# A change to a kernel

A Trainium2 kernel in Tile for eight cores. Each change is traced through the code before it is run; then its result is given, and at the end why.

## The inputs

From the reference program:

~~~python
kernel_name = 'mk_adaln_ffn_d1_seqx_r4_2280d0'
~~~

The reference program's inputs, by name, type and shape, before any split over the cores:

~~~text
x: bfloat16 [64, 64, 512]
cond_2048: bfloat16 [64, 512]
L0_cond_coupling: bfloat16 [512, 512]
L0_cond_bias: bfloat16 [512]
L0_ffn_gate_w: bfloat16 [8, 512]
L0_ffn_gate_bias: bfloat16 [8]
L0_ffn_shared_gw: bfloat16 [1408, 512]
L0_ffn_shared_dw: bfloat16 [512, 704]
L0_ffn_up_w: bfloat16 [8, 704, 512]
L0_ffn_down_w: bfloat16 [8, 512, 352]
~~~

## The kernel

This version passes the check below.

~~~python
import concourse.bass as bass
from concourse import mybir
from concourse.masks import make_identity
F32 = mybir.dt.float32
BF = mybir.dt.bfloat16
U32 = mybir.dt.uint32
AF = mybir.ActivationFunctionType
OP = mybir.AluOpType
DT, EPS, ALPHA, BETA, CL = 0.01, 0.08, 0.7, 0.8, 20.0
T = 64
GROUPS = [16, 16, 16, 12, 4]
ALL = [list(range(8))]
def input_shard_spec():
    c = ("core_a", "core_b", "hbm")
    return {"x": (c, None, None), "cond_2048": (c, None)}
def kernel(tc, ins, outs):
    nc = tc.nc
    V, S, G, PE = nc.vector, nc.scalar, nc.gpsimd, nc.tensor
    x, cond, out = ins["x"], ins["cond_2048"], outs[0]
    H = DT
    cs = [H / 2, H / 2, H, H / 6]
    a1, a2 = H / 2 * EPS, H * EPS
    with tc.sbuf_pool(name="const", bufs=1) as cp, tc.sbuf_pool(name="wk", bufs=3) as wk, \
         tc.sbuf_pool(name="fw", bufs=3) as fw, tc.sbuf_pool(name="grp", bufs=2) as gp, \
         tc.psum_pool(name="ps", bufs=1) as pp, tc.psum_pool(name="gu", bufs=2) as pgu, \
         tc.psum_pool(name="acc", bufs=1) as pacc, tc.psum_pool(name="misc", bufs=2) as pm:
        CT = cp.tile([128, 4, 512], BF, name="CT")
        nc.sync.dma_start_transpose(out=CT[:], in_=ins["L0_cond_coupling"][:, :])
        XT = cp.tile([128, 4, 512], BF, name="XT")
        nc.sync.dma_start_transpose(out=XT[:], in_=x[:, :, :].rearrange("b t n -> (b t) n"))
        cb = cp.tile([8, 512], BF, name="cb")
        nc.scalar.dma_start(out=cb[:], in_=cond[:, :])
        bb = cp.tile([4, 128], BF, name="bb")
        nc.scalar.dma_start(out=bb[:], in_=ins["L0_cond_bias"].rearrange("(a b) -> a b", b=128))
        gwb = cp.tile([8, 512], BF, name="gwb")
        nc.scalar.dma_start(out=gwb[:], in_=ins["L0_ffn_gate_w"][:, :])
        gbias = cp.tile([128, 8], BF, name="gbias")
        nc.gpsimd.dma_start(out=gbias[:], in_=ins["L0_ffn_gate_bias"].rearrange("(o e) -> o e", o=1).to_broadcast([128, 8]))
        SGT = cp.tile([128, 4, 1408], BF, name="SGT")
        nc.sync.dma_start_transpose(out=SGT[:], in_=ins["L0_ffn_shared_gw"][:, :])
        UPT = [cp.tile([128, 4, 704], BF, name=f"UPT{e}") for e in range(8)]
        DNT = [cp.tile([128, 3, 512], BF, name=f"DNT{e}") for e in range(8)]
        for e in range(8):
            nc.sync.dma_start_transpose(out=UPT[e][:], in_=ins["L0_ffn_up_w"][e, :, :])
            for j in range(3):
                w = 128 if j < 2 else 96
                if j < 2:
                    nc.sync.dma_start_transpose(out=DNT[e][:, j:j + 1, :], in_=ins["L0_ffn_down_w"][e, :, j * 128:j * 128 + 128])
        SDT = cp.tile([128, 6, 512], BF, name="SDT")
        for j in range(5):
            nc.sync.dma_start_transpose(out=SDT[:, j:j + 1, :], in_=ins["L0_ffn_shared_dw"][:, j * 128:j * 128 + 128])
        identf = cp.tile([128, 128], F32, name="identf")
        make_identity(nc, identf[:])
        identb = cp.tile([128, 128], BF, name="identb")
        V.tensor_copy(identb[:], identf[:])
        rag = cp.tile([128, 8, 4, 96], BF, name="rag")
        for e in range(8):
            nc.scalar.dma_start(out=rag[:, e, :, :], in_=ins["L0_ffn_down_w"][e, :, 256:352].rearrange("(a p) h -> p a h", p=128))
        rags = cp.tile([128, 4, 64], BF, name="rags")
        nc.scalar.dma_start(out=rags[:], in_=ins["L0_ffn_shared_dw"][:, 640:704].rearrange("(a p) h -> p a h", p=128))
        cbf = cp.tile([8, 512], F32, name="cbf")
        V.tensor_copy(cbf[:], cb[:])
        bbf = cp.tile([4, 128], F32, name="bbf")
        V.tensor_copy(bbf[:], bb[:])
        gwf = cp.tile([8, 512], F32, name="gwf")
        V.tensor_copy(gwf[:], gwb[:])
        gbf = cp.tile([128, 8], F32, name="gbf")
        V.tensor_copy(gbf[:], gbias[:])
        ps0 = pm.tile([128, 512], F32, name="mps")
        for k in range(4):
            PE.transpose(ps0[:, k * 8:k * 8 + 8], cbf[:, k * 128:(k + 1) * 128], identf[:8, :8])
        q = cp.tile([128, 4, 8], F32, name="q0")
        V.tensor_copy(q[:], ps0[:, 0:32].rearrange("p (a b) -> p a b", a=4))
        ps1 = pm.tile([128, 512], F32, name="mps")
        PE.transpose(ps1[:, 0:4], bbf[:, :], identf[:4, :4])
        biasT = cp.tile([128, 4], F32, name="biasT")
        V.tensor_copy(biasT[:], ps1[:, 0:4])
        ps2 = pm.tile([128, 512], F32, name="mps")
        for k in range(4):
            PE.transpose(ps2[:, k * 8:k * 8 + 8], gwf[:, k * 128:(k + 1) * 128], identf[:8, :8])
        GWT = cp.tile([128, 4, 8], F32, name="GWT")
        V.tensor_copy(GWT[:], ps2[:, 0:32].rearrange("p (a b) -> p a b", a=4))
        DR = cp.tile([128, T, 4, 8], F32, name="DR")
        for k in range(4):
            G.tensor_scalar(DR[:, :, k, :].rearrange("p t b -> p b t"), XT[:, k, :].rearrange("p (b t) -> p b t", t=T), biasT[:, k:k + 1], None, OP.add)
        iota8i = cp.tile([128, 8], mybir.dt.int32, name="iota8i")
        G.iota(iota8i[:], pattern=[[1, 8]], base=0, channel_multiplier=0)
        iota8 = cp.tile([128, 8], F32, name="iota8")
        V.tensor_copy(iota8[:], iota8i[:])
        for e in range(8):
            psr = pm.tile([128, 512], BF, name="mps")
            for a in range(4):
                PE.transpose(psr[:96, a * 128:(a + 1) * 128], rag[:, e, a, :], identb[:])
            nc.any.tensor_copy(DNT[e][:96, 2, :], psr[:96, :])
        psr = pm.tile([128, 512], BF, name="mps")
        for a in range(4):
            PE.transpose(psr[:64, a * 128:(a + 1) * 128], rags[:, a, :], identb[:])
        nc.any.tensor_copy(SDT[:64, 5, :], psr[:64, :])
        p = q
        QF = None
        def sh(name, dt=F32, pool=wk):
            return pool.tile([128, 4, 8], dt, name=name)
        def stt(o, i0, sc, i1, op0=OP.mult, op1=OP.add):
            V.scalar_tensor_tensor(o[:], i0[:], sc, i1[:], op0, op1)
        def pool_axpy(dst, a, sc, b):
            t_ = sh("ptmp")
            G.tensor_scalar(t_[:], a[:], sc, None, OP.mult)
            G.tensor_tensor(dst[:], t_[:], b[:], OP.add)
        def step(t, q, p, qdst):
            d = DR[:, t, :, :]
            g = sh("g")
            G.tensor_tensor(g[:], d, p[:], OP.subtract)
            D1 = sh("D1")
            pool_axpy(D1, g, H / 2, q)
            w = sh("w")
            wt = sh("wt")
            G.tensor_scalar(wt[:], p[:], -BETA, ALPHA, OP.mult, OP.add)
            G.tensor_tensor(w[:], wt[:], q[:], OP.add)
            ps_ = [p]
            qs = [q]
            Ds = [D1]
            for s in range(4):
                qc = qs[s]
                th = sh("th", BF)
                S.activation(th[:], qc[:], AF.Tanh)
                ic = [pp.tile([128, n, 8], F32, name=f"ic{i}") for i, n in enumerate((1, 1, 2))]
                ch = [(0, 1), (1, 2), (2, 4)]
                for i, (lo, hi) in enumerate(ch):
                    for m in range(lo, hi):
                        for k in range(4):
                            PE.matmul(ic[i][:, m - lo, :], CT[:, k, m * 128:(m + 1) * 128], th[:, k, :], start=(k == 0), stop=(k == 3))
                u = sh("u")
                stt(u, qc, -1.0 / 3, qc, OP.mult, OP.mult)
                v = sh("v")
                stt(v, u, 1.0, qc, OP.add, OP.mult)
                A = sh("A")
                if s < 3:
                    stt(A, v, cs[s], Ds[s])
                else:
                    stt(A, v, cs[s], E)
                qn = sh("qn")
                for i, (lo, hi) in enumerate(ch):
                    V.scalar_tensor_tensor(qn[:, lo:hi, :], ic[i][:], cs[s], A[:, lo:hi, :], OP.mult, OP.add)
                if s < 3:
                    pn = sh(f"p{s + 2}")
                    pool_axpy(pn, w, a1 if s < 2 else a2, p)
                    gg = sh("gg")
                    G.tensor_tensor(gg[:], d, pn[:], OP.subtract)
                    ps_.append(pn)
                    if s < 2:
                        D = sh("D")
                        pool_axpy(D, gg, cs[s + 1], q)
                        Ds.append(D)
                    else:
                        e1 = sh("e1")
                        pool_axpy(e1, qs[2], 2.0, qs[1])
                        e2 = sh("e2")
                        G.tensor_tensor(e2[:], e1[:], q[:], OP.subtract)
                        e3 = sh("e3")
                        G.tensor_tensor(e3[:], e2[:], qn[:], OP.add)
                        e4 = sh("e4")
                        G.tensor_scalar(e4[:], gg[:], H / 6, None, OP.mult)
                        E = sh("E")
                        pool_axpy(E, e3, 1.0 / 3, e4)
                    w = sh("w")
                    wt = sh("wt")
                    G.tensor_scalar(wt[:], pn[:], -BETA, ALPHA, OP.mult, OP.add)
                    G.tensor_tensor(w[:], wt[:], qn[:], OP.add)
                qs.append(qn)
            f1 = sh("f1")
            pool_axpy(f1, ps_[2], 2.0, ps_[1])
            f2 = sh("f2")
            G.tensor_tensor(f2[:], f1[:], ps_[3][:], OP.add)
            f3 = sh("f3")
            G.tensor_tensor(f3[:], f2[:], p[:], OP.subtract)
            f4 = sh("f4")
            G.tensor_scalar(f4[:], w[:], H / 6 * EPS, None, OP.mult)
            f5 = sh("f5")
            pool_axpy(f5, f3, 1.0 / 3, f4)
            pnext = sh("pnext")
            G.tensor_scalar(pnext[:], f5[:], CL, -CL, OP.min, OP.max)
            V.tensor_scalar(qdst[:], qs[4][:], CL, -CL, OP.min, OP.max)
            return pnext
        every_out = out[:, :, :].rearrange("(r b) t n -> t b r n", b=8)
        xtok = x[:, :, :].rearrange("b t n -> t b n")
        def ffn(t0, ts, QF):
            n = ts * 8
            xn = gp.tile([128, 512], BF, name="xn")
            for i in range(ts):
                nc.scalar.dma_start(out=xn[i * 8:i * 8 + 8, :], in_=x[:, t0 + i, :])
            QB = gp.tile([128, 4, 128], BF, name="QB")
            G.tensor_copy(QB[:, :, :n], QF[:, :, :n])
            lg = pm.tile([128, 512], F32, name="mps")
            for k in range(4):
                PE.matmul(lg[:n, 0:8], QF[:, k, :n], GWT[:, k, :], start=(k == 0), stop=(k == 3))
            ex = gp.tile([128, 8], F32, name="ex")
            S.activation(ex[:n], lg[:n, 0:8], AF.Exp, scale=-1.0)
            ex1 = gp.tile([128, 8], F32, name="ex1")
            V.tensor_scalar(ex1[:n], ex[:n], 1.0, None, OP.add)
            sc = gp.tile([128, 8], F32, name="sc")
            V.reciprocal(sc[:n], ex1[:n])
            sb = gp.tile([128, 8], F32, name="sb")
            V.tensor_tensor(sb[:n], sc[:n], gbf[:n], OP.add)
            mx = gp.tile([128, 8], F32, name="mx")
            V.max(mx[:n], sb[:n])
            mi = gp.tile([128, 8], U32, name="mi")
            V.max_index(mi[:n], mx[:n], sb[:n])
            mif = gp.tile([128, 2], F32, name="mif")
            V.tensor_copy(mif[:n], mi[:n, 0:2])
            o1 = gp.tile([128, 8], F32, name="o1")
            V.scalar_tensor_tensor(o1[:n], iota8[:n], mif[:n, 0:1], sc[:n], OP.is_equal, OP.mult)
            o2 = gp.tile([128, 8], F32, name="o2")
            V.scalar_tensor_tensor(o2[:n], iota8[:n], mif[:n, 1:2], sc[:n], OP.is_equal, OP.mult)
            wsum = gp.tile([128, 1], F32, name="wsum")
            ws = gp.tile([128, 8], F32, name="ws")
            V.tensor_tensor(ws[:n], o1[:n], o2[:n], OP.add)
            V.reduce_sum(wsum[:n], ws[:n], axis=mybir.AxisListType.X)
            wr = gp.tile([128, 1], F32, name="wr")
            V.reciprocal(wr[:n], wsum[:n])
            we = gp.tile([128, 8], BF, name="we")
            V.tensor_scalar(we[:n], ws[:n], wr[:n, 0:1], None, OP.mult)
            WE = gp.tile([128, 8, 128], BF, name="WE")
            for hf in range(2):
                wps = pm.tile([128, 512], F32, name="mps")
                for e in range(4):
                    ee = hf * 4 + e
                    PE.matmul(wps[:, e * 128:e * 128 + n], we[:n, ee:ee + 1].to_broadcast([n, 128]), identb[:n, :n], start=True, stop=True)
                S.activation(WE[:, hf * 4:hf * 4 + 4, :n], wps[:].rearrange("p (a b) -> p a b", a=4)[:, :, :n], AF.Copy)
            acc = pacc.tile([128, 512], F32, name="acc")
            jobs = []
            for j in range(6):
                w = 128 if j < 5 else 64
                jobs.append((SGT, 704 + j * 128, j * 128, w, SDT[:w, j, :], None))
            for e in range(8):
                for j in range(3):
                    w = 128 if j < 2 else 96
                    jobs.append((UPT[e], j * 128, 352 + j * 128, w, DNT[e][:w, j, :], e))
            for i, (W, go, uo, w, dn, e) in enumerate(jobs):
                gu = pgu.tile([128, 2, 128], F32, name="gu")
                for hf, o in ((0, go), (1, uo)):
                    for k in range(4):
                        PE.matmul(gu[:w, hf, :n], W[:, k, o:o + w], QB[:, k, :n], start=(k == 0), stop=(k == 3))
                tg = fw.tile([128, 128], F32, name="tg")
                S.activation(tg[:w, :n], gu[:w, 0, :n], AF.Tanh, scale=0.5)
                z = fw.tile([128, 128], F32, name="z")
                V.scalar_tensor_tensor(z[:w, :n], tg[:w, :n], 1.0, gu[:w, 0, :n], OP.add, OP.mult)
                h = fw.tile([128, 128], BF, name="h")
                V.scalar_tensor_tensor(h[:w, :n], z[:w, :n], 0.5, gu[:w, 1, :n], OP.mult, OP.mult)
                if e is not None:
                    h2 = fw.tile([128, 128], BF, name="h2")
                    G.tensor_tensor(h2[:w, :n], h[:w, :n], WE[:w, e, :n], OP.mult)
                    h = h2
                PE.matmul(acc[:n, :], h[:w, :n], dn, start=(i == 0), stop=(i == len(jobs) - 1))
            res = gp.tile([128, 512], BF, name="res")
            V.tensor_tensor(res[:n], acc[:n], xn[:n], OP.add)
            every = gp.tile([128, 8, 512], BF, name="every")
            with tc.collective(replica_groups=ALL, shared_outs=[every[:n]], sems=1) as cc:
                (recv,) = cc.sems
                inc = cc.remote_dma_broadcast_einops(every[:n], res[:n], remote_sem=recv, repeat="R p f -> S p R f")
                cc.wait_inc(recv, inc, acquire=[every[:n]])
            for i in range(ts):
                nc.sync.dma_start(out=every_out[t0 + i], in_=every[i * 8:i * 8 + 8, :, :])
        t0 = 0
        pend = None
        for ts in GROUPS:
            QF = gp.tile([128, 4, 128], F32, name="QF", bufs=3)
            for t in range(t0, t0 + ts):
                qdst = QF[:, :, (t - t0) * 8:(t - t0) * 8 + 8]
                p = step(t, q, p, qdst)
                q = qdst
            if pend:
                ffn(*pend)
            pend = (t0, ts, QF)
            t0 += ts
        ffn(*pend)
~~~

## The check

Each version is built for the chip and then run in the instruction-level simulator with its race detector on. The run must end, and the outputs must be finite and agree with the reference within bounds. A version can fail by a data race, a semaphore race, a deadlock, NaN or inf, wrong values, a read of memory that it has not written, or a refusal by the build. The simulator fills memory that was never written with NaN and refuses most reads of bytes that still belong to an earlier tile. Tile gives a tile its slot at its first write; tiles of one tag take their slots in the order in which the code first writes them, while other ready work may be reordered; a deadlock over slots is found when the kernel is built.

## Change 1, to the kernel above

~~~diff
--- before.py
+++ after.py
@@ -1,3 +1,4 @@
+import numpy as np
 import concourse.bass as bass
 from concourse import mybir
 from concourse.masks import make_identity
@@ -6,24 +7,60 @@
 U32 = mybir.dt.uint32
 AF = mybir.ActivationFunctionType
 OP = mybir.AluOpType
-DT, EPS, ALPHA, BETA, CL = 0.01, 0.08, 0.7, 0.8, 20.0
+ET = mybir.EngineType
+H, EPS, ALPHA, BETA, CL = 0.01, 0.08, 0.7, 0.8, 20.0
+SHIFT = ALPHA / BETA
 T = 64
 GROUPS = [16, 16, 16, 12, 4]
 ALL = [list(range(8))]
+CS = [H / 2, H / 2, H, H / 6]
+def linear_forms():
+    e = np.eye(6)
+    d, p, q, q2, q3, q4 = e
+    a1, a2 = H / 2 * EPS, H * EPS
+    p2 = p + a1 * (q - BETA * p)
+    p3 = p + a1 * (q2 - BETA * p2)
+    p4 = p + a2 * (q3 - BETA * p3)
+    g1 = H / 2 * (d - p)
+    d2 = q + H / 2 * (d - p2)
+    d3 = q + H * (d - p3)
+    en = (q2 + 2 * q3 - q) / 3 + H / 6 * (d - p4)
+    pn = (p2 + 2 * p3 + p4 - p) / 3 + a2 / 6 * (q4 - BETA * p4)
+    return np.stack([g1, d2, d3, en, pn])
+LF = linear_forms()
+KU = [-c / 3 for c in CS]
+KV = [CS[0] + 1.0, CS[1], CS[2], CS[3] + 1.0 / 3]
 def input_shard_spec():
     c = ("core_a", "core_b", "hbm")
     return {"x": (c, None, None), "cond_2048": (c, None)}
+class Tasks:
+    def __init__(self):
+        self.q = {"pe": [], "act": [], "dve": [], "pool": []}
+        self.now = 0
+    def add(self, eng, cost, fn, deps=()):
+        t = {"cost": cost, "fn": fn, "deps": list(deps), "at": None}
+        self.q[eng].append(t)
+        return t
+    def run(self, eng, budget):
+        Q = self.q[eng]
+        while Q and Q[0]["cost"] <= budget and all(d["at"] is not None and d["at"] < self.now for d in Q[0]["deps"]):
+            t = Q.pop(0)
+            t["fn"]()
+            t["at"] = self.now
+            budget -= t["cost"]
+    def flush(self):
+        while any(self.q.values()):
+            self.now += 1
+            for e in ("pe", "act", "dve", "pool"):
+                self.run(e, 2000)
 def kernel(tc, ins, outs):
     nc = tc.nc
     V, S, G, PE = nc.vector, nc.scalar, nc.gpsimd, nc.tensor
     x, cond, out = ins["x"], ins["cond_2048"], outs[0]
-    H = DT
-    cs = [H / 2, H / 2, H, H / 6]
-    a1, a2 = H / 2 * EPS, H * EPS
     with tc.sbuf_pool(name="const", bufs=1) as cp, tc.sbuf_pool(name="wk", bufs=3) as wk, \
-         tc.sbuf_pool(name="fw", bufs=3) as fw, tc.sbuf_pool(name="grp", bufs=2) as gp, \
-         tc.psum_pool(name="ps", bufs=1) as pp, tc.psum_pool(name="gu", bufs=2) as pgu, \
-         tc.psum_pool(name="acc", bufs=1) as pacc, tc.psum_pool(name="misc", bufs=2) as pm:
+         tc.sbuf_pool(name="fw", bufs=4) as fw, tc.sbuf_pool(name="grp", bufs=2) as gp, \
+         tc.psum_pool(name="ps", bufs=1) as pp, tc.psum_pool(name="gu", bufs=3) as pgu, \
+         tc.psum_pool(name="acc", bufs=1) as pacc, tc.psum_pool(name="misc", bufs=1) as pm:
         CT = cp.tile([128, 4, 512], BF, name="CT")
         nc.sync.dma_start_transpose(out=CT[:], in_=ins["L0_cond_coupling"][:, :])
         XT = cp.tile([128, 4, 512], BF, name="XT")
@@ -38,17 +75,15 @@
         nc.gpsimd.dma_start(out=gbias[:], in_=ins["L0_ffn_gate_bias"].rearrange("(o e) -> o e", o=1).to_broadcast([128, 8]))
         SGT = cp.tile([128, 4, 1408], BF, name="SGT")
         nc.sync.dma_start_transpose(out=SGT[:], in_=ins["L0_ffn_shared_gw"][:, :])
+        SDT = cp.tile([128, 6, 512], BF, name="SDT")
+        for j in range(5):
+            nc.sync.dma_start_transpose(out=SDT[:, j:j + 1, :], in_=ins["L0_ffn_shared_dw"][:, j * 128:j * 128 + 128])
         UPT = [cp.tile([128, 4, 704], BF, name=f"UPT{e}") for e in range(8)]
         DNT = [cp.tile([128, 3, 512], BF, name=f"DNT{e}") for e in range(8)]
         for e in range(8):
             nc.sync.dma_start_transpose(out=UPT[e][:], in_=ins["L0_ffn_up_w"][e, :, :])
-            for j in range(3):
-                w = 128 if j < 2 else 96
-                if j < 2:
-                    nc.sync.dma_start_transpose(out=DNT[e][:, j:j + 1, :], in_=ins["L0_ffn_down_w"][e, :, j * 128:j * 128 + 128])
-        SDT = cp.tile([128, 6, 512], BF, name="SDT")
-        for j in range(5):
-            nc.sync.dma_start_transpose(out=SDT[:, j:j + 1, :], in_=ins["L0_ffn_shared_dw"][:, j * 128:j * 128 + 128])
+            for j in range(2):
+                nc.sync.dma_start_transpose(out=DNT[e][:, j:j + 1, :], in_=ins["L0_ffn_down_w"][e, :, j * 128:j * 128 + 128])
         identf = cp.tile([128, 128], F32, name="identf")
         make_identity(nc, identf[:])
         identb = cp.tile([128, 128], BF, name="identb")
@@ -66,167 +101,121 @@
         V.tensor_copy(gwf[:], gwb[:])
         gbf = cp.tile([128, 8], F32, name="gbf")
         V.tensor_copy(gbf[:], gbias[:])
-        ps0 = pm.tile([128, 512], F32, name="mps")
+        mps = pm.tile([128, 512], F32, name="mps")
         for k in range(4):
-            PE.transpose(ps0[:, k * 8:k * 8 + 8], cbf[:, k * 128:(k + 1) * 128], identf[:8, :8])
-        q = cp.tile([128, 4, 8], F32, name="q0")
-        V.tensor_copy(q[:], ps0[:, 0:32].rearrange("p (a b) -> p a b", a=4))
-        ps1 = pm.tile([128, 512], F32, name="mps")
-        PE.transpose(ps1[:, 0:4], bbf[:, :], identf[:4, :4])
-        biasT = cp.tile([128, 4], F32, name="biasT")
-        V.tensor_copy(biasT[:], ps1[:, 0:4])
-        ps2 = pm.tile([128, 512], F32, name="mps")
+            PE.transpose(mps[:, k * 8:k * 8 + 8], cbf[:, k * 128:(k + 1) * 128], identf[:8, :8])
+        PE.transpose(mps[:, 32:36], bbf[:, :], identf[:4, :4])
         for k in range(4):
-            PE.transpose(ps2[:, k * 8:k * 8 + 8], gwf[:, k * 128:(k + 1) * 128], identf[:8, :8])
+            PE.transpose(mps[:, 64 + k * 8:72 + k * 8], gwf[:, k * 128:(k + 1) * 128], identf[:8, :8])
+        qraw0 = cp.tile([128, 4, 8], F32, name="qraw0")
+        V.tensor_copy(qraw0[:], mps[:, 0:32].rearrange("p (a b) -> p a b", a=4))
+        p0 = cp.tile([128, 32], F32, name="p0")
+        V.tensor_scalar(p0[:], mps[:, 0:32], -SHIFT, None, OP.add)
+        biasS = cp.tile([128, 4], F32, name="biasS")
+        V.tensor_scalar(biasS[:], mps[:, 32:36], -SHIFT, None, OP.add)
         GWT = cp.tile([128, 4, 8], F32, name="GWT")
-        V.tensor_copy(GWT[:], ps2[:, 0:32].rearrange("p (a b) -> p a b", a=4))
-        DR = cp.tile([128, T, 4, 8], F32, name="DR")
-        for k in range(4):
-            G.tensor_scalar(DR[:, :, k, :].rearrange("p t b -> p b t"), XT[:, k, :].rearrange("p (b t) -> p b t", t=T), biasT[:, k:k + 1], None, OP.add)
+        V.tensor_copy(GWT[:], mps[:, 64:96].rearrange("p (a b) -> p a b", a=4))
+        Q3 = [cp.tile([128, 4, 8, 4], F32, name=f"Q3_{i}") for i in range(6)]
+        for t_ in Q3:
+            V.memset(t_[:], 0.0)
+        DL = [cp.tile([128, 5, 32, 4], F32, name=f"DL{i}") for i in range(2)]
+        for t_ in DL:
+            G.memset(t_[:], 0.0)
+            for s in range(4):
+                G.memset(t_[:, s, :, 0:1], KU[s])
+                G.memset(t_[:, s, :, 2:3], KV[s])
+        CO = {}
+        for nm, col in (("p", 1), ("q", 2), ("q2", 3), ("q3", 4)):
+            CO[nm] = cp.tile([128, 5, 32], F32, name=f"co_{nm}")
+            for s in range(5):
+                V.memset(CO[nm][:, s, :], float(LF[s, col]))
+        DD = cp.tile([128, T, 5, 32], F32, name="DD")
+        G.memset(DD[:, :, 4, :], 0.0)
+        for s in range(4):
+            for k in range(4):
+                eng = (V, G)[k % 2]
+                eng.tensor_scalar(DD[:, :, s, k * 8:k * 8 + 8].rearrange("p t b -> p b t"), XT[:, k, :].rearrange("p (b t) -> p b t", t=T),
+                                  biasS[:, k:k + 1], float(LF[s, 0]), OP.add, OP.mult)
         iota8i = cp.tile([128, 8], mybir.dt.int32, name="iota8i")
         G.iota(iota8i[:], pattern=[[1, 8]], base=0, channel_multiplier=0)
         iota8 = cp.tile([128, 8], F32, name="iota8")
         V.tensor_copy(iota8[:], iota8i[:])
-        for e in range(8):
-            psr = pm.tile([128, 512], BF, name="mps")
-            for a in range(4):
-                PE.transpose(psr[:96, a * 128:(a + 1) * 128], rag[:, e, a, :], identb[:])
-            nc.any.tensor_copy(DNT[e][:96, 2, :], psr[:96, :])
-        psr = pm.tile([128, 512], BF, name="mps")
-        for a in range(4):
-            PE.transpose(psr[:64, a * 128:(a + 1) * 128], rags[:, a, :], identb[:])
-        nc.any.tensor_copy(SDT[:64, 5, :], psr[:64, :])
-        p = q
-        QF = None
-        def sh(name, dt=F32, pool=wk):
-            return pool.tile([128, 4, 8], dt, name=name)
-        def stt(o, i0, sc, i1, op0=OP.mult, op1=OP.add):
-            V.scalar_tensor_tensor(o[:], i0[:], sc, i1[:], op0, op1)
-        def pool_axpy(dst, a, sc, b):
-            t_ = sh("ptmp")
-            G.tensor_scalar(t_[:], a[:], sc, None, OP.mult)
-            G.tensor_tensor(dst[:], t_[:], b[:], OP.add)
-        def step(t, q, p, qdst):
-            d = DR[:, t, :, :]
-            g = sh("g")
-            G.tensor_tensor(g[:], d, p[:], OP.subtract)
-            D1 = sh("D1")
-            pool_axpy(D1, g, H / 2, q)
-            w = sh("w")
-            wt = sh("wt")
-            G.tensor_scalar(wt[:], p[:], -BETA, ALPHA, OP.mult, OP.add)
-            G.tensor_tensor(w[:], wt[:], q[:], OP.add)
-            ps_ = [p]
-            qs = [q]
-            Ds = [D1]
-            for s in range(4):
-                qc = qs[s]
-                th = sh("th", BF)
-                S.activation(th[:], qc[:], AF.Tanh)
-                ic = [pp.tile([128, n, 8], F32, name=f"ic{i}") for i, n in enumerate((1, 1, 2))]
-                ch = [(0, 1), (1, 2), (2, 4)]
-                for i, (lo, hi) in enumerate(ch):
-                    for m in range(lo, hi):
-                        for k in range(4):
-                            PE.matmul(ic[i][:, m - lo, :], CT[:, k, m * 128:(m + 1) * 128], th[:, k, :], start=(k == 0), stop=(k == 3))
-                u = sh("u")
-                stt(u, qc, -1.0 / 3, qc, OP.mult, OP.mult)
-                v = sh("v")
-                stt(v, u, 1.0, qc, OP.add, OP.mult)
-                A = sh("A")
-                if s < 3:
-                    stt(A, v, cs[s], Ds[s])
-                else:
-                    stt(A, v, cs[s], E)
-                qn = sh("qn")
-                for i, (lo, hi) in enumerate(ch):
-                    V.scalar_tensor_tensor(qn[:, lo:hi, :], ic[i][:], cs[s], A[:, lo:hi, :], OP.mult, OP.add)
-                if s < 3:
-                    pn = sh(f"p{s + 2}")
-                    pool_axpy(pn, w, a1 if s < 2 else a2, p)
-                    gg = sh("gg")
-                    G.tensor_tensor(gg[:], d, pn[:], OP.subtract)
-                    ps_.append(pn)
-                    if s < 2:
-                        D = sh("D")
-                        pool_axpy(D, gg, cs[s + 1], q)
-                        Ds.append(D)
-                    else:
-                        e1 = sh("e1")
-                        pool_axpy(e1, qs[2], 2.0, qs[1])
-                        e2 = sh("e2")
-                        G.tensor_tensor(e2[:], e1[:], q[:], OP.subtract)
-                        e3 = sh("e3")
-                        G.tensor_tensor(e3[:], e2[:], qn[:], OP.add)
-                        e4 = sh("e4")
-                        G.tensor_scalar(e4[:], gg[:], H / 6, None, OP.mult)
-                        E = sh("E")
-                        pool_axpy(E, e3, 1.0 / 3, e4)
-                    w = sh("w")
-                    wt = sh("wt")
-                    G.tensor_scalar(wt[:], pn[:], -BETA, ALPHA, OP.mult, OP.add)
-                    G.tensor_tensor(w[:], wt[:], qn[:], OP.add)
-                qs.append(qn)
-            f1 = sh("f1")
-            pool_axpy(f1, ps_[2], 2.0, ps_[1])
-            f2 = sh("f2")
-            G.tensor_tensor(f2[:], f1[:], ps_[3][:], OP.add)
-            f3 = sh("f3")
-            G.tensor_tensor(f3[:], f2[:], p[:], OP.subtract)
-            f4 = sh("f4")
-            G.tensor_scalar(f4[:], w[:], H / 6 * EPS, None, OP.mult)
-            f5 = sh("f5")
-            pool_axpy(f5, f3, 1.0 / 3, f4)
-            pnext = sh("pnext")
-            G.tensor_scalar(pnext[:], f5[:], CL, -CL, OP.min, OP.max)
-            V.tensor_scalar(qdst[:], qs[4][:], CL, -CL, OP.min, OP.max)
-            return pnext
         every_out = out[:, :, :].rearrange("(r b) t n -> t b r n", b=8)
-        xtok = x[:, :, :].rearrange("b t n -> t b n")
+        TK = Tasks()
+        def weight_tasks():
+            for e in range(9):
+                psr = {}
+                w = 96 if e < 8 else 64
+                def tr(e=e, psr=psr, w=w):
+                    psr["t"] = pm.tile([128, 512], BF, name="mps")
+                    for a in range(4):
+                        src = rag[:, e, a, :] if e < 8 else rags[:, a, :]
+                        PE.transpose(psr["t"][:w, a * 128:(a + 1) * 128], src, identb[:])
+                def ev(e=e, psr=psr, w=w):
+                    dst = DNT[e][:w, 2, :] if e < 8 else SDT[:w, 5, :]
+                    S.activation(dst, psr["t"][:w, :], AF.Copy)
+                a_ = TK.add("pe", 250, tr, [prev_ev] if e else [])
+                prev_ev = TK.add("act", 560, ev, [a_])
+            return prev_ev
         def ffn(t0, ts, QF):
             n = ts * 8
+            L = {}
             xn = gp.tile([128, 512], BF, name="xn")
             for i in range(ts):
-                nc.scalar.dma_start(out=xn[i * 8:i * 8 + 8, :], in_=x[:, t0 + i, :])
+                nc.sync.dma_start(out=xn[i * 8:i * 8 + 8, :], in_=x[:, t0 + i, :])
             QB = gp.tile([128, 4, 128], BF, name="QB")
-            G.tensor_copy(QB[:, :, :n], QF[:, :, :n])
-            lg = pm.tile([128, 512], F32, name="mps")
-            for k in range(4):
-                PE.matmul(lg[:n, 0:8], QF[:, k, :n], GWT[:, k, :], start=(k == 0), stop=(k == 3))
-            ex = gp.tile([128, 8], F32, name="ex")
-            S.activation(ex[:n], lg[:n, 0:8], AF.Exp, scale=-1.0)
-            ex1 = gp.tile([128, 8], F32, name="ex1")
-            V.tensor_scalar(ex1[:n], ex[:n], 1.0, None, OP.add)
-            sc = gp.tile([128, 8], F32, name="sc")
-            V.reciprocal(sc[:n], ex1[:n])
-            sb = gp.tile([128, 8], F32, name="sb")
-            V.tensor_tensor(sb[:n], sc[:n], gbf[:n], OP.add)
-            mx = gp.tile([128, 8], F32, name="mx")
-            V.max(mx[:n], sb[:n])
-            mi = gp.tile([128, 8], U32, name="mi")
-            V.max_index(mi[:n], mx[:n], sb[:n])
-            mif = gp.tile([128, 2], F32, name="mif")
-            V.tensor_copy(mif[:n], mi[:n, 0:2])
-            o1 = gp.tile([128, 8], F32, name="o1")
-            V.scalar_tensor_tensor(o1[:n], iota8[:n], mif[:n, 0:1], sc[:n], OP.is_equal, OP.mult)
-            o2 = gp.tile([128, 8], F32, name="o2")
-            V.scalar_tensor_tensor(o2[:n], iota8[:n], mif[:n, 1:2], sc[:n], OP.is_equal, OP.mult)
-            wsum = gp.tile([128, 1], F32, name="wsum")
-            ws = gp.tile([128, 8], F32, name="ws")
-            V.tensor_tensor(ws[:n], o1[:n], o2[:n], OP.add)
-            V.reduce_sum(wsum[:n], ws[:n], axis=mybir.AxisListType.X)
-            wr = gp.tile([128, 1], F32, name="wr")
-            V.reciprocal(wr[:n], wsum[:n])
-            we = gp.tile([128, 8], BF, name="we")
-            V.tensor_scalar(we[:n], ws[:n], wr[:n, 0:1], None, OP.mult)
-            WE = gp.tile([128, 8, 128], BF, name="WE")
+            tqb = TK.add("act", 500, lambda: S.activation(QB[:, :, :n], QF[:, :, :n], AF.Copy))
+            def tl(nm, shape, dt=F32):
+                L[nm] = gp.tile(shape, dt, name=nm)
+                return L[nm]
+            def gate():
+                L["lg"] = pm.tile([128, 512], F32, name="mps")
+                for k in range(4):
+                    PE.matmul(L["lg"][:n, 0:8], QF[:, k, :n], GWT[:, k, :], start=(k == 0), stop=(k == 3))
+            def gact():
+                S.activation(tl("lt", [128, 8])[:n], L["lg"][:n, 0:8], AF.Tanh, scale=0.5)
+                S.activation(tl("ls", [128, 8])[:n], L["lg"][:n, 0:8], AF.Silu)
+            steps = [
+                lambda: V.tensor_scalar(tl("lm", [128, 8])[:n], L["lg"][:n, 0:8], -1.0, None, OP.min),
+                lambda: V.tensor_scalar(tl("mk", [128, 8])[:n], L["lg"][:n, 0:8], -1.0, None, OP.is_lt),
+                lambda: V.reciprocal(tl("lr", [128, 8])[:n], L["lm"][:n]),
+                lambda: V.tensor_scalar(tl("s1", [128, 8])[:n], L["lt"][:n], 0.5, 0.5, OP.mult, OP.add),
+                lambda: V.tensor_tensor(tl("s2", [128, 8])[:n], L["ls"][:n], L["lr"][:n], OP.mult),
+                lambda: V.tensor_tensor(tl("s3", [128, 8])[:n], L["s2"][:n], L["s1"][:n], OP.subtract),
+                lambda: V.tensor_tensor(tl("s4", [128, 8])[:n], L["s3"][:n], L["mk"][:n], OP.mult),
+                lambda: V.tensor_tensor(tl("sc", [128, 8])[:n], L["s4"][:n], L["s1"][:n], OP.add),
+                lambda: V.tensor_tensor(tl("sb", [128, 8])[:n], L["sc"][:n], gbf[:n], OP.add),
+                lambda: V.max(tl("mx", [128, 8])[:n], L["sb"][:n]),
+                lambda: V.max_index(tl("mi", [128, 8], U32)[:n], L["mx"][:n], L["sb"][:n]),
+                lambda: V.tensor_copy(tl("mif", [128, 2])[:n], L["mi"][:n, 0:2]),
+                lambda: V.scalar_tensor_tensor(tl("o1", [128, 8])[:n], iota8[:n], L["mif"][:n, 0:1], L["sc"][:n], OP.is_equal, OP.mult),
+                lambda: V.scalar_tensor_tensor(tl("o2", [128, 8])[:n], iota8[:n], L["mif"][:n, 1:2], L["sc"][:n], OP.is_equal, OP.mult),
+                lambda: V.tensor_tensor(tl("ws", [128, 8])[:n], L["o1"][:n], L["o2"][:n], OP.add),
+                lambda: V.reduce_sum(tl("wsum", [128, 1])[:n], L["ws"][:n], axis=mybir.AxisListType.X),
+                lambda: V.reciprocal(tl("wr", [128, 1])[:n], L["wsum"][:n]),
+                lambda: V.tensor_scalar(tl("we", [128, 8], BF)[:n], L["ws"][:n], L["wr"][:n, 0:1], None, OP.mult),
+            ]
+            tg0 = TK.add("pe", 400, gate, [tqb] + ([self_prev["misc"]] if self_prev["misc"] else []))
+            tga = TK.add("act", 220, gact, [tg0])
+            prev = tga
+            for f in steps:
+                prev = TK.add("dve", 80, f, [prev] if prev is tga else [tga])
+            tl("WE", [128, 8, 128], BF)
+            tcp = prev
             for hf in range(2):
-                wps = pm.tile([128, 512], F32, name="mps")
-                for e in range(4):
-                    ee = hf * 4 + e
-                    PE.matmul(wps[:, e * 128:e * 128 + n], we[:n, ee:ee + 1].to_broadcast([n, 128]), identb[:n, :n], start=True, stop=True)
-                S.activation(WE[:, hf * 4:hf * 4 + 4, :n], wps[:].rearrange("p (a b) -> p a b", a=4)[:, :, :n], AF.Copy)
-            acc = pacc.tile([128, 512], F32, name="acc")
+                def wmm(hf=hf):
+                    L["wps"] = pm.tile([128, 512], F32, name="mps")
+                    for e in range(4):
+                        ee = hf * 4 + e
+                        PE.matmul(L["wps"][:, e * 128:e * 128 + n], L["we"][:n, ee:ee + 1].to_broadcast([n, 128]), identb[:n, :n], start=True, stop=True)
+                tm_ = TK.add("pe", 220, wmm, [tcp])
+                for e2 in range(2):
+                    def wcp(hf=hf, e2=e2):
+                        S.activation(L["WE"][:, hf * 4 + e2 * 2:hf * 4 + e2 * 2 + 2, :n],
+                                     L["wps"][:].rearrange("p (a b) -> p a b", a=4)[:, e2 * 2:e2 * 2 + 2, :n], AF.Copy)
+                    tcp = TK.add("act", 310, wcp, [tm_])
+            self_prev["misc"] = tcp
+            tWE = tcp
             jobs = []
             for j in range(6):
                 w = 128 if j < 5 else 64
@@ -235,41 +224,174 @@
                 for j in range(3):
                     w = 128 if j < 2 else 96
                     jobs.append((UPT[e], j * 128, 352 + j * 128, w, DNT[e][:w, j, :], e))
+            nj = len(jobs)
+            st = [dict() for _ in jobs]
+            dn_t = []
+            def down_task(i, W, w, dn, e):
+                def down():
+                    if i == 0:
+                        L["acc"] = pacc.tile([128, 512], F32, name="acc")
+                    PE.matmul(L["acc"][:n, :], st[i]["h"][:w, :n], dn, start=(i == 0), stop=(i == nj - 1))
+                deps = [st[i]["th"]]
+                if i == 0 and self_prev["acc"]:
+                    deps.append(self_prev["acc"])
+                st[i]["td"] = TK.add("pe", 220, down, deps)
+            LAG = 3
             for i, (W, go, uo, w, dn, e) in enumerate(jobs):
-                gu = pgu.tile([128, 2, 128], F32, name="gu")
-                for hf, o in ((0, go), (1, uo)):
+                d0 = [tqb]
+                hist = self_prev["h"]
+                if len(hist) >= 3:
+                    d0.append(hist[-3])
+                def mmg(i=i, W=W, o=go, w=w):
+                    st[i]["gu"] = pgu.tile([128, 2, 128], F32, name="gu")
                     for k in range(4):
-                        PE.matmul(gu[:w, hf, :n], W[:, k, o:o + w], QB[:, k, :n], start=(k == 0), stop=(k == 3))
-                tg = fw.tile([128, 128], F32, name="tg")
-                S.activation(tg[:w, :n], gu[:w, 0, :n], AF.Tanh, scale=0.5)
-                z = fw.tile([128, 128], F32, name="z")
-                V.scalar_tensor_tensor(z[:w, :n], tg[:w, :n], 1.0, gu[:w, 0, :n], OP.add, OP.mult)
-                h = fw.tile([128, 128], BF, name="h")
-                V.scalar_tensor_tensor(h[:w, :n], z[:w, :n], 0.5, gu[:w, 1, :n], OP.mult, OP.mult)
+                        PE.matmul(st[i]["gu"][:w, 0, :n], W[:, k, o:o + w], QB[:, k, :n], start=(k == 0), stop=(k == 3))
+                def mmu(i=i, W=W, o=uo, w=w):
+                    for k in range(4):
+                        PE.matmul(st[i]["gu"][:w, 1, :n], W[:, k, o:o + w], QB[:, k, :n], start=(k == 0), stop=(k == 3))
+                t1 = TK.add("pe", 215, mmg, d0)
+                t2 = TK.add("pe", 215, mmu, d0)
+                def act(i=i, w=w):
+                    st[i]["sg"] = fw.tile([128, 128], BF, name="sg")
+                    S.activation(st[i]["sg"][:w, :n], st[i]["gu"][:w, 0, :n], AF.Silu)
+                t3 = TK.add("act", 200, act, [t1, t2])
+                half = [(0, n)] if n <= 64 else [(0, 64), (64, n)]
+                def hmul(lo, hi, i=i, w=w):
+                    if lo == 0:
+                        st[i]["h"] = fw.tile([128, 128], BF, name="h")
+                    V.tensor_tensor(st[i]["h"][:w, lo:hi], st[i]["sg"][:w, lo:hi], st[i]["gu"][:w, 1, lo:hi], OP.mult)
+                for lo, hi in half:
+                    t4 = TK.add("dve", 127, lambda lo=lo, hi=hi, f=hmul: f(lo, hi), [t3])
+                self_prev["h"].append(t4)
+                st[i]["th"] = t4
                 if e is not None:
-                    h2 = fw.tile([128, 128], BF, name="h2")
-                    G.tensor_tensor(h2[:w, :n], h[:w, :n], WE[:w, e, :n], OP.mult)
-                    h = h2
-                PE.matmul(acc[:n, :], h[:w, :n], dn, start=(i == 0), stop=(i == len(jobs) - 1))
-            res = gp.tile([128, 512], BF, name="res")
-            V.tensor_tensor(res[:n], acc[:n], xn[:n], OP.add)
-            every = gp.tile([128, 8, 512], BF, name="every")
-            with tc.collective(replica_groups=ALL, shared_outs=[every[:n]], sems=1) as cc:
-                (recv,) = cc.sems
-                inc = cc.remote_dma_broadcast_einops(every[:n], res[:n], remote_sem=recv, repeat="R p f -> S p R f")
-                cc.wait_inc(recv, inc, acquire=[every[:n]])
-            for i in range(ts):
-                nc.sync.dma_start(out=every_out[t0 + i], in_=every[i * 8:i * 8 + 8, :, :])
-        t0 = 0
-        pend = None
-        for ts in GROUPS:
-            QF = gp.tile([128, 4, 128], F32, name="QF", bufs=3)
-            for t in range(t0, t0 + ts):
-                qdst = QF[:, :, (t - t0) * 8:(t - t0) * 8 + 8]
-                p = step(t, q, p, qdst)
-                q = qdst
-            if pend:
-                ffn(*pend)
-            pend = (t0, ts, QF)
-            t0 += ts
-        ffn(*pend)
+                    def wmul(i=i, w=w, e=e):
+                        h2 = fw.tile([128, 128], BF, name="h2")
+                        V.tensor_tensor(h2[:w, :n], st[i]["h"][:w, :n], L["WE"][:w, e, :n], OP.mult)
+                        st[i]["h"] = h2
+                    st[i]["th"] = TK.add("dve", 127, wmul, [t4, tWE])
+                if i >= LAG:
+                    down_task(i - LAG, *[jobs[i - LAG][a] for a in (0, 3, 4, 5)])
+            for i in range(nj - LAG, nj):
+                down_task(i, *[jobs[i][a] for a in (0, 3, 4, 5)])
+            last = st[nj - 1]["td"]
+            res = tl("res", [128, 512], BF)
+            for c in range(4):
+                lastd = TK.add("dve", 200, lambda c=c: V.tensor_tensor(res[:n, c * 128:(c + 1) * 128], L["acc"][:n, c * 128:(c + 1) * 128], xn[:n, c * 128:(c + 1) * 128], OP.add), [last])
+            self_prev["acc"] = lastd
+            def send():
+                every = gp.tile([128, 8, 512], BF, name="every")
+                with tc.collective(replica_groups=ALL, shared_outs=[every[:n]], sems=1) as cc:
+                    (recv,) = cc.sems
+                    inc = cc.remote_dma_broadcast_einops(every[:n], res[:n], remote_sem=recv, repeat="R p f -> S p R f")
+                    cc.wait_inc(recv, inc, acquire=[every[:n]])
+                for i in range(ts):
+                    nc.sync.dma_start(out=every_out[t0 + i], in_=every[i * 8:i * 8 + 8, :, :])
+            TK.add("pool", 300, send, [lastd])
+        self_prev = {"misc": None, "acc": None, "h": []}
+        CH = [(0, 1), (1, 2), (2, 4)]
+        with tc.manual_schedule(engines={ET.PE, ET.Activation, ET.DVE, ET.Pool}):
+            self_prev["misc"] = weight_tasks()
+            q3 = Q3[0]
+            for c in range(3):
+                V.tensor_copy(q3[:, :, :, c + 1], qraw0[:])
+            qi = 1
+            par = 0
+            D = DL[0]
+            def begin_p(D, t, p):
+                gg = wk.tile([128, 32], F32, name="gg")
+                G.tensor_scalar(gg[:], p[:], float(LF[0, 1]), None, OP.mult)
+                G.tensor_tensor(D[:, 0, :, 3], gg[:], DD[:, t, 0, :], OP.add)
+                Mp = wk.tile([128, 5, 32], F32, name="Mp")
+                G.tensor_tensor(Mp[:, 1:5, :], p[:].unsqueeze(1).to_broadcast([128, 4, 32]), CO["p"][:, 1:5, :], OP.mult)
+                G.tensor_tensor(D[:, 1:5, :, 3], Mp[:, 1:5, :], DD[:, t, 1:5, :], OP.add)
+            def accum(D, nm, lo, qq):
+                M = wk.tile([128, 5, 32], F32, name="Mq")
+                qv = qq[:, :, :, 1].rearrange("p a b -> p (a b)").unsqueeze(1).to_broadcast([128, 5 - lo, 32])
+                G.tensor_tensor(M[:, lo:5, :], qv, CO[nm][:, lo:5, :], OP.mult)
+                G.tensor_tensor(D[:, lo:5, :, 3], D[:, lo:5, :, 3], M[:, lo:5, :], OP.add)
+            begin_p(D, 0, p0)
+            thsrc = qraw0
+            t0 = 0
+            first = True
+            for ts in GROUPS:
+                QF = gp.tile([128, 4, 128], F32, name="QF", bufs=3)
+                for t in range(t0, t0 + ts):
+                    for s in range(4):
+                        TK.now += 1
+                        th = []
+                        for lo, hi in CH:
+                            th_ = wk.tile([128, hi - lo, 8], BF, name=f"th{lo}")
+                            src = thsrc[:, lo:hi, :] if s == 0 else q3[:, lo:hi, :, 1]
+                            S.activation(th_[:], src, AF.Tanh)
+                            th += [th_[:, i, :] for i in range(hi - lo)]
+                        if s == 0 and t > 0:
+                            S.activation(QFp[:, :, qcol:qcol + 8], q3[:, :, :, 1], AF.Copy)
+                        TK.run("act", 420)
+                        As = wk.tile([128, 4, 8, 4], F32, name="As")
+                        Af, qf, df = (a.rearrange("p a b c -> p (a b c)") for a in (As[:], q3[:], q3[:]))
+                        dfl = D[:, s, :, :].rearrange("p a b -> p (a b)")
+                        if s == 0:
+                            V.tensor_tensor_scan(Af[:, 0:64], qf[:, 0:64], dfl[:, 0:64], 0.0, OP.mult, OP.add)
+                            V.tensor_tensor_scan(Af[:, 64:128], qf[:, 64:128], dfl[:, 64:128], 0.0, OP.mult, OP.add)
+                        else:
+                            V.tensor_tensor_scan(Af[:], qf[:], dfl[:], 0.0, OP.mult, OP.add)
+                        if s == 3:
+                            pacc_ = wk.tile([128, 32], F32, name="pac")
+                            V.scalar_tensor_tensor(pacc_[:], q3[:, :, :, 1].rearrange("p a b -> p (a b)"), float(LF[4, 5]), D[:, 4, :, 3], OP.mult, OP.add)
+                        TK.run("dve", 170)
+                        if s < 3:
+                            accum(D, ("q", "q2", "q3")[s], s + 1, q3)
+                        else:
+                            pn = wk.tile([128, 32], F32, name="pn")
+                            G.tensor_scalar(pn[:], pacc_[:], CL - SHIFT, -CL - SHIFT, OP.min, OP.max)
+                            if t + 1 < T:
+                                Dn = DL[(t + 1) % 2]
+                                begin_p(Dn, t + 1, pn)
+                        TK.run("pool", 300)
+                        ic = [pp.tile([128, hi - lo, 8], F32, name=f"ic{lo}") for lo, hi in CH]
+                        def dst(m):
+                            return ic[m][:, 0, :] if m < 2 else ic[2][:, m - 2, :]
+                        def mm(m, k):
+                            PE.matmul(dst(m), CT[:, k, m * 128:(m + 1) * 128], th[k], start=(k == 0 and m != 3), stop=(k == 3), skip_group_check=True)
+                        for k in range(2):
+                            for m in range(4):
+                                mm(m, k)
+                        for m in range(4):
+                            for k in (2, 3):
+                                mm(m, k)
+                        TK.run("pe", 440)
+                        if s < 3:
+                            qn = Q3[qi % 6]
+                            qi += 1
+                            for i, (lo, hi) in enumerate(CH):
+                                w = (hi - lo) * 8
+                                V.scalar_tensor_tensor(qn[:, lo:hi, :, 1:4].rearrange("p a b c -> p (a b) c"),
+                                                       ic[i][:].rearrange("p a b -> p (a b)").unsqueeze(2).to_broadcast([128, w, 3]), CS[s],
+                                                       As[:, lo:hi, :, 3].rearrange("p a b -> p (a b)").unsqueeze(2).to_broadcast([128, w, 3]), OP.mult, OP.add)
+                            q3 = qn
+                        else:
+                            qraw = wk.tile([128, 4, 8], F32, name="qraw")
+                            for i, (lo, hi) in enumerate(CH):
+                                V.scalar_tensor_tensor(qraw[:, lo:hi, :], ic[i][:], CS[s], As[:, lo:hi, :, 3], OP.mult, OP.add)
+                            qn = Q3[qi % 6]
+                            qi += 1
+                            for lo, hi in ((0, 2), (2, 4)):
+                                V.tensor_scalar(qn[:, lo:hi, :, 1:4].rearrange("p a b c -> p (a b) c"),
+                                                qraw[:, lo:hi, :].rearrange("p a b -> p (a b)").unsqueeze(2).to_broadcast([128, 16, 3]), CL, -CL, OP.min, OP.max)
+                            q3 = qn
+                            thsrc = qraw
+                            QFp, qcol = QF, (t - t0) * 8
+                            if t + 1 < T:
+                                D = Dn
+                        TK.run("dve", 130)
+                if t == T - 1:
+                    S.activation(QFp[:, :, qcol:qcol + 8], q3[:, :, :, 1], AF.Copy)
+                TK.now += 1
+                pend = (t0, ts, QF)
+                t0 += ts
+                if t == T - 1:
+                    ffn(*pend)
+                else:
+                    ffn(*pend)
+            TK.flush()
~~~

### Trace

1. Hunks in diff order.
   - Constants and `linear_forms()` replace the per-stage p arithmetic.
   - `Tasks` adds per-engine FIFOs with a cost per entry.
   - Pools: `fw` 3→4, `gu` 2→3, `misc` 2→1.
   - `SDT` loads move earlier.
   - Setup packs three transposes into one `mps` tile and adds `Q3`, `DL`, `CO`, `DD`.
   - The ragged weight transposes become `weight_tasks`.
   - `ffn` is turned into queued tasks, touching `mps`, `gu`, `acc`, `xn`, `QB`, `QF`, `sg`, `h`, `h2`, `res`, `every`.
   - The time loop is rewritten inside `tc.manual_schedule(...)` for PE, ACT, DVE and Pool, with `TK.run` calls and a final `TK.flush()`.

2. PSUM space: `ic0`, `ic1`, `ic2` take 3 banks, `gu` 3, `acc` 1, `mps` 1, which makes 8. That is exactly full and fits.

3. SBUF space. The const pool: weights and raw loads come to about 105 KB, `DD` is 64·5·32·4 = 40960, `DL` 5120, `Q3` 3072, `CO` 2560, for about 161800 in all. `wk` is about 7100, `fw` 3072, `gp` 26624 for two of each large tile plus 6144 for three `QF`, and a little over 1 KB of small ones. About 206000 against about 212,800 usable, so there is room of roughly 6.8 KB.

4. Does the shared `ic2` bank lose a partial sum? `start=(k == 0 and m != 3)`: at k=0, m=2 clears the bank's bits, then m=3 finds its columns clear and overwrites. Later k accumulate both. The Trainium skill's PSUM page allows exactly this: one first-matmul flag in the bank and disjoint columns. The k=0 sweep runs m=2 before m=3, so it closes.

5. Do the scans compute the right value? Each group of four in `q3` is (0, q, q, q), with addends (KU, 0, KV, D). Results: KU, KU·q, KU·q²+KV, then q·(KU·q²+KV)+D. The zero in column 0, from `V.memset(t_[:], 0.0)`, resets the recurrence between groups, and only columns 1:4 are rewritten. `KV[0]` holds the extra q because row `g1` omits it, and `KV[3]` holds the q4/3 that row `en` omits. The shift by ALPHA/BETA is applied to p and d alike, so d−p is unchanged and ALPHA vanishes. Values agree.

6. Rotation in the FFN queues, if the tasks run. `mmg(i)` needs the `gu` of i−3, and `d0.append(hist[-3])` is its `hmul`. `hmul(i)` needs `h` of i−4; `down(i-4)` sits ahead of `mmg(i)` in the PE queue, since LAG is 3. `L["wps"]` is replaced only after the second `wcp` of the first half. These orders hold.

7. When do the tasks run? `run` pops the head only while `Q[0]["cost"] <= budget`, and the budget is a fresh argument on each call. In the time loop the ACT call is `TK.run("act", 420)`. The first ACT entry is `prev_ev = TK.add("act", 560, ev, [a_])`, and 560 > 420. The head never pops, on any of the 256 stages. Even past the nine `ev` entries, `tqb` has cost 500, also above 420.

8. Consequence for the other queues. PE issues `tr` for e=0 (250 ≤ 440). `tr` for e=1 depends on `ev` 0, whose `"at"` stays None, so PE stops there. The DVE and Pool queues depend on ACT and stay blocked. Every FFN task of all five groups is therefore issued only by `TK.flush()` with budget 2000, after the whole time loop.

9. Does the loop need anything those tasks free? `QF = gp.tile(..., name="QF", bufs=3)` is taken once per group, and `GROUPS` has five entries.
   - Group 0 (t 0–15) takes slot 0; its first write is issued at t=1, s=0, which copies step 0's state.
   - Groups 1 and 2 take slots 1 and 2.
   - Group 3 starts at t=48. Its first write is issued at t=49, s=0: `S.activation(QFp[:, :, qcol:qcol + 8], q3[:, :, :, 1], AF.Copy)`. It needs the slot of group 0.

10. What releases group 0's slot? Its readers: `tqb`, `S.activation(QB[:, :, :n], QF[:, :, :n], AF.Copy)` on ACT, and `gate` on PE. Both come from the flush. The write at t=49 and `tqb` for group 0 are both on ACT, and ACT is in the manual schedule's engine set, so its instructions keep the order of issue: the write stands before `tqb`. The write waits for `tqb` to release the slot, and `tqb` stands behind the write. That is a cycle on one engine.

11. Could the order be escaped? Could the fourth tile simply overwrite the first? Group 0's tile still has recorded readers, `tqb` and `gate`, since both closures hold `QF` of that call. The slot is held until all accessors finish. Could ACT be reordered? The printed `engines={ET.PE, ET.Activation, ET.DVE, ET.Pool}` fixes it; the builder's internals for this are not printed, but the name and the hand-made interleave leave no other reading. Three slots for five groups cannot hold the backlog.

12. Remaining places. `xn` has two slots and is written by SP at the `ffn` call; group 2's load waits on group 0's `res`, which is likewise only in the flush. SP is outside the manual set, so this alone need not close a cycle. The flush itself ends, since its largest cost is 560. `ev` for e=8 precedes every FFN ACT entry, so `SDT[:64,5,:]` is written before `down(5)` reads it.

13. Weighing: the arithmetic, the banks and the task rotations hold. The cost of 560 against a per-call budget of 420 defers all readers of `QF` past the fourth `QF` write on the same in-order engine. That is certain on every schedule and met when slots are assigned, ahead of any run. The forecast is a deadlock found at build.

Verdict before the run: it deadlocks (chance of passing: 7 in 100).

### Result

The version deadlocked.

~~~text
concourse.bass_interp.DeadlockException: Deadlock detected!
Tile xn_7270 (needed by I-7271, InstDMACopy from kernel.py::165) is waiting for a slot of tag 'xn' (without tag= or offset=, a tile's tag is its name) of pool 'grp' (bufs=2); all of that tag's slots are held by xn_2620, xn_4945.
Tile QF_7290 (needed by I-7441, InstActivation from kernel.py::329) is waiting for a slot of tag 'QF' (without tag= or offset=, a tile's tag is its name) of pool 'grp' (bufs=3); all of that tag's slots are held by QF_2640, QF_311, QF_4965.
If the tiles on a line above must be live at the same time, raise bufs= for their tag or give some of them another tag.
Core 0, ins I-7471, InstActivation from kernel.py::326 deadlocked waiting for instruction I-7441, InstActivation from kernel.py::329 to start in instruction I-7471
Core 0, ins I-7473, InstActivation from kernel.py::326 deadlocked waiting for instruction I-7471, InstActivation from kernel.py::326 to start in instruction I-7473
Core 0, ins I-7475, InstActivation from kernel.py::326 deadlocked waiting for instruction I-7473, InstActivation from kernel.py::326 to start in instruction I-7475
Core 0, ins I-7484, InstMatmult from kernel.py::356 deadlocked waiting for instruction I-7471, InstActivation from kernel.py::326 to complete in instruction I-7484
Core 0, ins I-7485, InstMatmult from kernel.py::356 deadlocked waiting for instruction I-7471, InstActivation from kernel.py::326 to complete in instruction I-7485
Core 0, ins I-7485, InstMatmult from kernel.py::356 deadlocked waiting for instruction I-7484, InstMatmult from kernel.py::356 to start in instruction I-7485
Core 0, ins I-7486, InstMatmult from kernel.py::356 deadlocked waiting for instruction I-7485, InstMatmult from kernel.py::356 to start in instruction I-7486
Core 0, ins I-7487, InstMatmult from kernel.py::356 deadlocked waiting for instruction
~~~

## Trying a fix

Steps 7 and 10 found it: I-7441 writes QF_7290 while `tqb`, at 500 behind 560-cost entries, never passes 420. The residual adds, at 200 against 170 and 130, are stuck likewise and keep xn_2620 from xn_7270. Budgets must cover costs; each `xn` load belongs beside its group's gate.

~~~diff
--- before.py
+++ after.py
@@ -162,6 +162,4 @@
             L = {}
             xn = gp.tile([128, 512], BF, name="xn")
-            for i in range(ts):
-                nc.sync.dma_start(out=xn[i * 8:i * 8 + 8, :], in_=x[:, t0 + i, :])
             QB = gp.tile([128, 4, 128], BF, name="QB")
             tqb = TK.add("act", 500, lambda: S.activation(QB[:, :, :n], QF[:, :, :n], AF.Copy))
@@ -170,4 +168,6 @@
                 return L[nm]
             def gate():
+                for i in range(ts):
+                    nc.sync.dma_start(out=xn[i * 8:i * 8 + 8, :], in_=x[:, t0 + i, :])
                 L["lg"] = pm.tile([128, 512], F32, name="mps")
                 for k in range(4):
@@ -328,5 +328,5 @@
                         if s == 0 and t > 0:
                             S.activation(QFp[:, :, qcol:qcol + 8], q3[:, :, :, 1], AF.Copy)
-                        TK.run("act", 420)
+                        TK.run("act", 560)
                         As = wk.tile([128, 4, 8, 4], F32, name="As")
                         Af, qf, df = (a.rearrange("p a b c -> p (a b c)") for a in (As[:], q3[:], q3[:]))
@@ -340,5 +340,5 @@
                             pacc_ = wk.tile([128, 32], F32, name="pac")
                             V.scalar_tensor_tensor(pacc_[:], q3[:, :, :, 1].rearrange("p a b -> p (a b)"), float(LF[4, 5]), D[:, 4, :, 3], OP.mult, OP.add)
-                        TK.run("dve", 170)
+                        TK.run("dve", 200)
                         if s < 3:
                             accum(D, ("q", "q2", "q3")[s], s + 1, q3)
~~~

Every queue head now fits a budget. A group needs about 66 stages, so the gates of groups 0 and 1 are issued near stages 66 and 131, before the fourth and fifth `QF` writes near 197 and 245. Each `xn` load follows the residual adds two groups back. No tile grows. The remaining risk is a hidden fault in the new scan, the Silu gate or the collective under the manual order, none of which the deadlocked run reached. Chance of passing: 77 in 100.

The patched version passed the check.

The check passed, which bears out the budget cause; the patched version was not run on a chip. The patch cures the fault: FFN tasks can now pop during the loop. The three parts, the ACT budget, the DVE budget and the moved `xn` load, were not tried apart. The ACT budget is needed by the printed costs, since at 420 steps 7 to 10 stand unchanged; whether the DVE budget and the moved load are needed as well stays open. The stage counts in the forecast are estimates that the pass does not confirm.

## Why change 1 failed

The rule comes from the condition in `run` and from in-order issue: a first write into a reused slot must not precede, on an engine whose order is fixed, the readers that free the slot. A head task dearer than every budget its engine is given defers all behind it to the flush. Before the change, `ffn(*pend)` issued a group's readers whole inside the loop, one group late, well ahead of the fourth `QF` tile.

On a chip. The build stops while the instructions are being ordered, so no program exists and nothing reaches a chip.

The trace in hindsight. The forecast was right. Steps 7 to 10 decided it, and they hold. The result supports step 11, which had rested on the name and on an unprinted builder: the ACT instructions in the message wait for one another in the order of issue. The `xn` wait of step 12 also appears in the message, but whether it would close a cycle alone stays open, because the patched version both moved that load and freed the `res` adds. The trace left out one comparison: the `res` cost of 200 exceeds both DVE budgets, so that queue would have stuck even with ACT freed.

To carry over. When work is moved into a cost-limited queue, compare every task's cost with each engine's budget per call. If one can never pop, or the queue only lags, count how many tiles of each tag the loop writes before the readers of the first are issued. A count above the tag's `bufs=` deadlocks when, on an engine whose order is fixed, those readers stand behind the write that waits for their slot.
